# A change to a kernel

A Trainium2 kernel in raw Bass. Each change is traced through the code before it is run; then its result is given, and at the end why.

## The inputs

From the reference program:

~~~python
kernel_name = 'mk_audio_tower_d1_tok_audfeat1024_r4_018d99'
~~~

The reference program's inputs, by name, type and shape:

~~~text
x: float32 [64, 125, 64]
L0_tok_w_temporal: float32 [64, 1, 32]
L0_tok_w_proj: float32 [256, 64]
L0_tok_b_proj: float32 [256]
L0_tok_ln_gamma: float32 [256]
L0_tok_ln_beta: float32 [256]
L0_attn_W_qkv: float32 [16, 256, 48]
L0_attn_W_out: float32 [16, 16, 256]
L0_ffn_gate_w: float32 [256, 8]
L0_ffn_Wu: float32 [8, 256, 64]
L0_ffn_Wv: float32 [8, 256, 64]
L0_ffn_Wo: float32 [8, 64, 256]
~~~

## The kernel

This version passes the check below. Parts that the changes do not touch are left out, as marked.

~~~python
from contextlib import ExitStack
import concourse.bass as bass
from concourse import mybir
B, T, C = 64, 125, 64
S, D = 24, 256
NH, HD = 16, 16
E, R = 8, 64
TAPS, STRIDE, GPAD = 32, 4, 4
EPS = 1e-5
G = 4
BG = B // G
TOK = BG * S
NJ = TOK // 128
SG = S // NJ
Q4 = BG // 4
NF = E * R // 128
NP = 4 + NJ
T4 = 4
SPAN = STRIDE * T4 * (S // T4 - 1)
K_DVE, K_ACT = 4, 3
K_POOL = 8 - K_DVE - K_ACT
PAD = 8
# ... lines 23 to 25 left out
ALU = mybir.AluOpType
ACT = mybir.ActivationFunctionType
X = mybir.AxisListType.X
def build(nc, x_in, band_in, taps_in, wproj_in, gamma_in, beta_in, wqkv_in, wout_in, gate_in, wup_in, wdown_in,
          constf_in, constb_in, out, v_scratch, o_scratch):
    with ExitStack() as ctx:
        def sb(name, shape, dt=F32):
            return ctx.enter_context(nc.sbuf_tensor(name, shape, dt))
        def sem(name):
            return ctx.enter_context(nc.semaphore(name))
        bank = [ctx.enter_context(nc.psum_tensor(f"bank{i}", [128, 512], F32)) for i in range(8)]
# ... lines 37 to 40 left out
        wproj = sb("wproj", [C + 1, D])
# ... lines 42 to 45 left out
        gate = sb("gate", [128, 2, E])
        wup = sb("wup", [128, 2, 2 * E * R])
        wdown = sb("wdown", [128, NF, D])
# ... lines 49 to 55 left out
        ones = sb("ones", [128, 128])
        neghalf = sb("neghalf", [128, NJ])
        toep = sb("toep", [T, C, S])
        y_b = sb("y_b", [B, C, S])
        yT = sb("yT", [C + 1, G, NJ, SG, BG])
        wsum = sb("wsum", [128, D])
        h_raw = sb("h_raw", [128, NJ, D])
        h_cent = sb("h_cent", [128, NJ, D])
        hres = sb("hres", [128, G * NJ, D])
        z1 = sb("z1", [128, NJ, D])
        zT = sb("zT", [128, 2, TOK])
        stats = [sb(f"stats{i}", [128, NJ, 6]) for i in range(3)]
        meanvar = [sb(f"meanvar{i}", [128, NJ, 2]) for i in range(3)]
# ... lines 69 to 83 left out
        z2 = sb("z2", [128, NJ, D])
        z2T = sb("z2T", [128, 2, TOK])
        logitT = sb("logitT", [E, TOK])
        logits = sb("logits", [128, NJ, E])
# ... lines 88 to 101 left out
        sT = sb("sT", [128, NF, TOK])
        out_sb = sb("out_sb", [128, NJ, D])
# ... lines 104 to 115 left out
        pe_proj, pe_h, pe_zT = sem("pe_proj"), sem("pe_h"), sem("pe_zT")
        pe_z2T, pe_logit, pe_logits = sem("pe_z2T"), sem("pe_logit"), sem("pe_logits")
        pe_up, pe_score, pe_wbc = sem("pe_up"), sem("pe_score"), sem("pe_wbc")
        pe_pT, pe_o, pe_y = sem("pe_pT"), sem("pe_o"), sem("pe_y")
        act_toep, act_yb, act_yT, act_wsum = sem("act_toep"), sem("act_yb"), sem("act_yT"), sem("act_wsum")
        act_kexp, act_wexp = sem("act_kexp"), sem("act_wexp")
        act_proj, act_h, act_zT = sem("act_proj"), sem("act_h"), sem("act_zT")
        act_z2T, act_logit, act_egap = sem("act_z2T"), sem("act_logit"), sem("act_egap")
        act_tanh, act_exp, act_pT = sem("act_tanh"), sem("act_exp"), sem("act_pT")
        dve_ones, dve_taps = sem("dve_ones"), sem("dve_taps")
        dve_toep, dve_yb, dve_yT, dve_kexp = sem("dve_toep"), sem("dve_yb"), sem("dve_yT"), sem("dve_kexp")
        dve_cent, dve_h1 = sem("dve_cent"), sem("dve_h1")
        dve_stats = [sem(f"dve_stats{i}") for i in range(3)]
        dve_mv = [sem(f"dve_mv{i}") for i in range(3)]
        dve_z1, dve_rw, dve_h2, dve_z2 = sem("dve_z1"), sem("dve_rw"), sem("dve_h2"), sem("dve_z2")
        dve_logits, dve_top, dve_topi, dve_topf = sem("dve_logits"), sem("dve_top"), sem("dve_topi"), sem("dve_topf")
# ... lines 132 to 134 left out
        dve_max, dve_sub, dve_sum, dve_rsum, dve_o, dve_y = (
            sem("dve_max"), sem("dve_sub"), sem("dve_sum"), sem("dve_rsum"), sem("dve_o"), sem("dve_y"))
        pool_zero, pool_kexp = sem("pool_zero"), sem("pool_kexp")
        pool_var = [sem(f"pool_var{i}") for i in range(3)]
        pool_rstd = [sem(f"pool_rstd{i}") for i in range(3)]
        N_ZERO = 3
        def y_rows(k, m):
            rows = bank[YT_BANK[k]][0:C, m * NJ * B:(m + 1) * NJ * B]
            return (yT[0:C, :, :, 2 * k + m, :].rearrange("c g j b -> c j g b"),
                    rows.rearrange("c (j g b) -> c j g b", j=NJ, g=G))
        YT_BANK = [0, 1, 2, 5]
        block = ctx.enter_context(nc.Block())
        @block.sync
        def _(sp):
            for k in range(T4):
                sp.dma_start(taps_rep[k * TAPS:(k + 1) * TAPS, :], taps_in).then_inc(ld_small, 16)
            sp.dma_start(band[:, :], band_in).then_inc(ld_small, 16)
            for i in range(4):
                q = C // 8
                sp.dma_start(x_sb[:, i * q:(i + 1) * q, :, :], x_in[:, i * q:(i + 1) * q, :, :]
                             ).then_inc(ld_x[i], 16)
            sp.dma_start(wup[:, :, :], wup_in.rearrange("(c p) n -> p c n", p=128)).then_inc(ld_ffn, 16)
            sp.dma_start(wdown[:, :, :], wdown_in.rearrange("(c p) n -> p c n", p=128)).then_inc(ld_ffn, 16)
            sp.dma_start(gate[:, :, :], gate_in.rearrange("(c p) n -> p c n", p=128)).then_inc(ld_ffn, 16)
            def attend(g):
                sp.wait_ge(act_proj, NP * (g + 1))
                if g >= 1:
                    sp.wait_ge(v_loaded, 64 * g)
                sp.dma_start(v_scratch.rearrange("j p d -> p j d"), v_sb[:, :, :]).then_inc(v_stored, 16)
                sp.wait_ge(v_stored, 16 * (g + 1))
                sp.wait_ge(pool_zero, N_ZERO)
                if g >= 1:
                    sp.wait_ge(pe_o, Q4 * g)
                rows = v_scratch.rearrange("j p d -> (j p) d").rearrange("(b k) (n c) -> k b n c", k=S, n=4)
                for n in range(4):
                    sp.dma_start(vdiag[n * S:(n + 1) * S, :, n, :, :].rearrange("k b g h -> k b (g h)"),
                                 rows[:, :, n, :]).then_inc(v_loaded, 16)
                for u in range(Q4):
                    sp.wait_ge(dve_o, Q4 * g + u + 1)
                    if g >= 1 and u == 0:
                        sp.wait_ge(r_loaded, 16 * SG * g)
                    sp.dma_start(o_scratch[u], o_sb[:, u, :, :].rearrange("p h n -> p (h n)")).then_inc(o_stored, 16)
                sp.wait_ge(o_stored, 64 * (g + 1))
                if g >= 1:
                    sp.wait_ge(dve_rw, g)
                for k in range(SG):
                    src = bass.AP(tensor=o_scratch.tensor, offset=o_scratch.offset + k * NJ * NH,
                                  ap=[[32 * D, BG], [S * NH, D // NH], [1, NJ * NH]])
                    sp.dma_start(r_sb[k * BG:(k + 1) * BG, :, :, :].rearrange("p d j n -> p d (j n)"), src
                                 ).then_inc(r_loaded, 16)
            def store(c):
                sp.wait_ge(dve_y, NJ * (c + 1))
                dst = out[c * BG:(c + 1) * BG].rearrange("b (s j) d -> s b (j d)", j=NJ)
                sp.dma_start(dst, out_sb[:, :, :].rearrange("p j d -> p (j d)")).then_inc(out_stored, 16)
            for i in range(G + 1):
                if i < G:
                    attend(i)
                if i >= 1:
                    store(i - 1)
            sp.wait_ge(out_stored, 16 * G)
        @block.gpsimd
        def _(pool):
            pool.memset(vdiag[:, :, :, :, :], 0.0).then_inc(pool_zero, 1)
            pool.memset(qT[:, :, TOK:TOK + PAD], 0.0).then_inc(pool_zero, 1)
            pool.memset(neghalf[:, :], -0.5).then_inc(pool_zero, 1)
            pool.wait_ge(pool_zero, N_ZERO)
            pool.wait_ge(ld_const, 32)
            def rsqrt(k, n):
                pool.wait_ge(dve_mv[k], NJ * (n + 1))
                pool.tensor_scalar(vareps[k][:, :], meanvar[k][:, :, 1], EPS, None, ALU.add).then_inc(pool_var[k], 1)
                pool.wait_ge(pool_var[k], n + 1)
                pool.tensor_tensor(rstd[k][:, :], vareps[k][:, :], neghalf[:, :], ALU.pow).then_inc(pool_rstd[k], 1)
            def expand_keys(g, half):
                pool.wait_ge(act_proj, NP * g + half + 1)
                if g >= 1 and half == 0:
                    pool.wait_ge(pe_score, Q4 * g)
                for n in range(K_DVE + K_ACT, 8):
                    pool.tensor_scalar(kexp[:, half, n, :], kT[:, half, :], headsel[:, n:n + 1], None, ALU.mult
                                       ).then_inc(pool_kexp, 1)
            rsqrt(0, 0)
            rsqrt(1, 0)
            for i in range(G + 1):
                if i >= 1:
                    rsqrt(2, i - 1)
                if i < G:
                    expand_keys(i, 0)
                    expand_keys(i, 1)
                if i + 1 < G:
                    rsqrt(0, i + 1)
                    rsqrt(1, i + 1)
        @block.scalar
        def _(act):
            act.dma_start(constf[:, :], constf_in).then_inc(ld_const, 16)
            act.dma_start(constb[:, :], constb_in).then_inc(ld_const, 16)
            act.dma_start(wproj[:, :], wproj_in).then_inc(ld_front, 16)
            act.dma_start(gamma[:, :], gamma_in.partition_broadcast(128)).then_inc(ld_front, 16)
            act.dma_start(beta[:, :], beta_in.partition_broadcast(128)).then_inc(ld_front, 16)
# ... lines 232 to 241 left out
            for k in range(0, 4, 2):
                act.wait_ge(pe_yT, k + 1)
                for m in range(2):
                    act.copy(*y_rows(k, m)).then_inc(act_yT, 1)
            def copy_wsum():
                act.wait_ge(pe_wsum, 1)
                act.copy(wsum[:, :], bank[5][:, 0:D]).then_inc(act_wsum, 1)
            NJ1 = NP - 3
            def project(g):
                for k in range(NP):
                    act.wait_ge(pe_proj, NP * g + k + 1)
                    p = bank[k % 2]
                    if k < 2:
                        if g >= 1 and k == 0:
                            act.wait_ge(pool_kexp, 2 * K_POOL * g)
                            act.wait_ge(dve_kexp, 2 * K_DVE * g)
                        ins = act.copy(kT[:, k, :], p[:, 0:TOK])
                    elif k < 4:
                        if g >= 1:
                            act.wait_ge(pe_score, Q4 * g)
                        ins = act.mul(qT[:, k - 2, 0:TOK], p[:, 0:TOK], HD ** -0.5)
                    else:
                        if g >= 1:
                            act.wait_ge(v_stored, 16 * g)
                        ins = act.copy(v_sb[:, k - 4, :], p[:, 0:D])
                    ins.then_inc(act_proj, 1)
                    if k >= 3:
                        act.wait_ge(ld_const, 32)
                        act.wait_ge(act_proj, NP * g + 2)
                        for m in range(2 * K_ACT * (k - 3) // NJ1, 2 * K_ACT * (k - 2) // NJ1):
                            half, n = m // K_ACT, K_DVE + m % K_ACT
                            act.activation(kexp[:, half, n, :], kT[:, half, :], ACT.Copy,
                                           scale=headsel[:, n:n + 1]).then_inc(act_kexp, 1)
            def front_h(n):
                for j in range(NJ):
                    act.wait_ge(pe_h, NJ * n + j + 1)
                    if n >= 1:
                        act.wait_ge(dve_cent, NJ * n)
                    act.copy(h_raw[:, j, :], bank[6 + j % 2][:, 0:D]).then_inc(act_h, 1)
            def front_zT(n):
                if n >= 1:
                    act.wait_ge(pe_proj, NP * n)
                for k in range(2):
                    act.wait_ge(pe_zT, 2 * n + k + 1)
                    act.copy(zT[:, k, 0:TOK].rearrange("p (b s j) -> p j s b", b=BG, j=NJ),
                             bank[7 - k][:, 0:TOK].rearrange("p (j s b) -> p j s b", j=NJ, s=SG)
                             ).then_inc(act_zT, 1)
            def feed_z2T(c):
                for k in range(2):
                    act.wait_ge(pe_z2T, 2 * c + k + 1)
                    if c >= 1:
                        act.wait_ge(pe_up, 8 * c)
                    act.copy(z2T[:, k, :], bank[7 - k][:, 0:TOK]).then_inc(act_z2T, 1)
                act.wait_ge(pe_logit, c + 1)
                act.copy(logitT[:, :], bank[7][0:E, 0:TOK]).then_inc(act_logit, 1)
            def tanh(c, j):
                act.wait_ge(pe_up, 8 * c + 2 * j + 1)
                if j >= 2:
                    act.wait_ge(dve_up, 8 * c + 2 * j - 3)
                act.activation(th[:, j % 2, :], bank[0][:, 0:TOK], ACT.Tanh, scale=0.5).then_inc(act_tanh, 1)
            def exp_gap(c):
                act.wait_ge(dve_gap, c + 1)
                act.activation(egap[:, :], gap[:, :], ACT.Exp).then_inc(act_egap, 1)
            def expand_weights(c):
                act.wait_ge(dve_wt, c + 1)
                if c >= 1:
                    act.wait_ge(pe_wbc, NF * c)
                act.copy(wexp[:, :, :, :], wt[:, :, :].unsqueeze(3).to_broadcast([128, NJ, E, R])
                         ).then_inc(act_wexp, 1)
            def exp_scores(g, u):
                act.wait_ge(dve_sub, Q4 * g + u + 1)
                act.activation(probs[:, u, :], probs[:, u, :], ACT.Exp).then_inc(act_exp, 1)
            def evac_pT(g, u):
                act.wait_ge(pe_pT, Q4 * g + u + 1)
                if g >= 1 and u == 0:
                    act.wait_ge(pe_o, Q4 * g)
                act.copy(pT[:, u, :, :], bank[4][0:4 * S, :].rearrange("p (n q) -> p n q", n=4)
                         ).then_inc(act_pT, 1)
            front_h(0)
            front_zT(0)
            for i in range(G + 1):
                attend, feed = i < G, i >= 1
                if attend:
                    project(i)
                if i == 0:
                    copy_wsum()
                if i + 1 < G:
                    front_h(i + 1)
                if attend:
                    exp_scores(i, 0)
                if feed:
                    feed_z2T(i - 1)
                if attend:
                    exp_scores(i, 1)
                if feed:
                    tanh(i - 1, 0)
                if attend:
                    evac_pT(i, 0)
                    exp_scores(i, 2)
                if feed:
                    exp_gap(i - 1)
                    tanh(i - 1, 1)
                if attend:
                    evac_pT(i, 1)
                    exp_scores(i, 3)
                if feed:
                    tanh(i - 1, 2)
                if attend:
                    evac_pT(i, 2)
                    evac_pT(i, 3)
                if feed:
                    expand_weights(i - 1)
                    tanh(i - 1, 3)
                if i + 1 < G:
                    front_zT(i + 1)
        @block.vector
        def _(dve):
            dve.memset(taps[:, :, :], 0.0).then_inc(dve_ones, 1)
            dve.memset(ones[:, :], 1.0).then_inc(dve_ones, 1)
            dve.memset(yT[C:C + 1, :, :, :, :], 1.0).then_inc(dve_ones, 1)
            dve.wait_ge(ld_small, 16 * (1 + T4))
            dve.wait_ge(dve_ones, 1)
# ... lines 364 to 372 left out
            for k in range(1, 4, 2):
                dve.wait_ge(pe_yT, k + 1)
                for m in range(2):
                    dve.tensor_copy(*y_rows(k, m)).then_inc(dve_yT, 1)
            def layer_stats(k, n, src):
                for j in range(NJ):
                    dve.bn_stats(stats[k][:, j, :], src(j)).then_inc(dve_stats[k], 1)
                for j in range(NJ):
                    dve.wait_ge(dve_stats[k], NJ * n + j + 1)
                    dve.bn_aggr(meanvar[k][:, j, :], stats[k][:, j, :]).then_inc(dve_mv[k], 1)
            def normalise(k, n, dst, src, done):
                dve.wait_ge(pool_rstd[k], n + 1)
                for j in range(NJ):
                    dve.tensor_scalar(dst(j), src(j), meanvar[k][:, j, 0:1], rstd[k][:, j:j + 1],
                                      ALU.subtract, ALU.mult).then_inc(done, 1)
            def front_stats(n):
                dve.wait_ge(act_h, NJ * (n + 1))
                layer_stats(0, n, lambda j: h_raw[:, j, :])
                dve.wait_ge(dve_mv[0], NJ * (n + 1))
                for j in range(NJ):
                    dve.scalar_tensor_tensor(out=h_cent[:, j, :], in0=h_raw[:, j, :], scalar=meanvar[0][:, j, 0:1],
                                             in1=gamma[:, :], op0=ALU.subtract, op1=ALU.mult).then_inc(dve_cent, 1)
            def front_affine(n):
                dve.wait_ge(pool_rstd[0], n + 1)
                dve.wait_ge(dve_cent, NJ * (n + 1))
                for j in range(NJ):
                    dve.scalar_tensor_tensor(out=hres[:, NJ * n + j, :], in0=h_cent[:, j, :],
                                             scalar=rstd[0][:, j:j + 1], in1=beta[:, :], op0=ALU.mult, op1=ALU.add
                                             ).then_inc(dve_h1, 1)
                dve.wait_ge(dve_h1, NJ * (n + 1))
                layer_stats(1, n, lambda j: hres[:, NJ * n + j, :])
            def front_norm2(n):
                if n >= 1:
                    dve.wait_ge(pe_zT, 2 * n)
                normalise(1, n, lambda j: z1[:, j, :], lambda j: hres[:, NJ * n + j, :], dve_z1)
            def expand_keys(g):
                for half in range(2):
                    dve.wait_ge(act_proj, NP * g + half + 1)
                    if g >= 1 and half == 0:
                        dve.wait_ge(pe_score, Q4 * g)
                    for n in range(K_DVE):
                        dve.tensor_scalar(kexp[:, half, n, :], kT[:, half, :], headsel[:, n:n + 1], None, ALU.mult
                                          ).then_inc(dve_kexp, 1)
            def feed_residual(c):
                dve.wait_ge(r_loaded, 16 * SG * (c + 1))
                dve.tensor_tensor(rw[:, :, :].rearrange("p j (n d) -> p j n d", n=NH),
                                  r_sb[:, :, :, :].rearrange("p d j n -> p j n d"),
                                  wsum[:, :].rearrange("p (n d) -> p n d", n=NH).unsqueeze(1)
                                  .to_broadcast([128, NJ, NH, D // NH]), ALU.mult).then_inc(dve_rw, 1)
                dve.wait_ge(dve_rw, c + 1)
                h = hres[:, NJ * c:NJ * c + NJ, :]
                dve.tensor_tensor(h, h, rw[:, :, :], ALU.add).then_inc(dve_h2, 1)
                dve.wait_ge(dve_h2, c + 1)
                layer_stats(2, c, lambda j: hres[:, NJ * c + j, :])
            def feed_norm(c):
                if c >= 1:
                    dve.wait_ge(pe_z2T, 2 * c)
                normalise(2, c, lambda j: z2[:, j, :], lambda j: hres[:, NJ * c + j, :], dve_z2)
            def feed_gate(c):
                dve.wait_ge(pe_logits, c + 1)
                dve.tensor_copy(logits[:, :, :], bank[6][:, 0:NJ * E].rearrange("p (j e) -> p j e", j=NJ)
                                ).then_inc(dve_logits, 1)
                dve.wait_ge(dve_logits, c + 1)
                for j in range(NJ):
                    dve.max(top[:, j, :], logits[:, j, :]).then_inc(dve_top, 1)
                dve.wait_ge(dve_top, NJ * (c + 1))
                dve.tensor_tensor(gap[:, :], top[:, :, 1], top[:, :, 0], ALU.subtract).then_inc(dve_gap, 1)
                for j in range(NJ):
                    dve.max_index(topi[:, j, :], top[:, j, :], logits[:, j, :]).then_inc(dve_topi, 1)
                dve.wait_ge(dve_topi, NJ * (c + 1))
                dve.tensor_copy(topf[:, :, :], topi[:, :, :]).then_inc(dve_topf, 1)
            def feed_weights(c):
                dve.wait_ge(act_egap, c + 1)
                dve.tensor_scalar(egap1[:, :], egap[:, :], 1.0, 2.0, ALU.add, ALU.mult).then_inc(dve_e1, 1)
                dve.wait_ge(dve_e1, c + 1)
                dve.reciprocal(w_first[:, :], egap1[:, :]).then_inc(dve_w1, 1)
                dve.wait_ge(dve_w1, c + 1)
                dve.tensor_tensor(w_second[:, :], egap[:, :], w_first[:, :], ALU.mult).then_inc(dve_w2, 1)
                dve.wait_ge(dve_topf, c + 1)
                dve.wait_ge(dve_w2, c + 1)
                for j in range(NJ):
                    dve.tensor_scalar(wa[:, j, :], iota, topf[:, j, 0:1], w_first[:, j:j + 1],
                                      ALU.is_equal, ALU.mult).then_inc(dve_wab, 1)
                    dve.tensor_scalar(wb[:, j, :], iota, topf[:, j, 1:2], w_second[:, j:j + 1],
                                      ALU.is_equal, ALU.mult).then_inc(dve_wab, 1)
                dve.wait_ge(dve_wab, 2 * NJ * (c + 1))
                if c >= 1:
                    dve.wait_ge(act_wexp, c)
                dve.tensor_tensor(wt[:, :, :], wa[:, :, :], wb[:, :, :], ALU.add).then_inc(dve_wt, 1)
            def feed_gated(c, j):
                dve.wait_ge(act_tanh, NF * c + j + 1)
                dve.scalar_tensor_tensor(out=ug[:, j % 2, :], in0=th[:, j % 2, :], scalar=1.0,
                                         in1=bank[0][:, 0:TOK], op0=ALU.add, op1=ALU.mult).then_inc(dve_up, 1)
                dve.wait_ge(dve_up, 8 * c + 2 * j + 1)
                dve.wait_ge(pe_up, 8 * c + 2 * j + 2)
                if c >= 1:
                    dve.wait_ge(pe_y, NJ * c)
                dve.tensor_tensor(sT[:, j, :], ug[:, j % 2, :], bank[1][:, 0:TOK], ALU.mult).then_inc(dve_up, 1)
            def feed_scale(c, j):
                dve.wait_ge(pe_wbc, NF * c + j + 1)
                dve.wait_ge(dve_up, 8 * c + 2 * j + 2)
                dve.tensor_tensor(sT[:, j, :], sT[:, j, :], bank[2 + j % 2][:, 0:TOK], ALU.mult).then_inc(dve_s, 1)
            def feed_out(c):
                if c >= 1:
                    dve.wait_ge(out_stored, 16 * c)
                for j in range(NJ):
                    dve.wait_ge(pe_y, NJ * c + j + 1)
                    dve.tensor_tensor(out_sb[:, j, :], bank[7 - j % 2][:, 0:D], hres[:, NJ * c + j, :], ALU.add
                                      ).then_inc(dve_y, 1)
            def shift_scores(g, u):
                if g >= 1 and u == 0:
                    dve.wait_ge(pe_pT, Q4 * g)
                sc = bank[2 + u % 2][:, 0:NH * S].rearrange("p (n k) -> p n k", n=NH)
                dve.wait_ge(pe_score, Q4 * g + u + 1)
                dve.tensor_reduce(smax[:, u, :], sc, X, ALU.max).then_inc(dve_max, 1)
                dve.wait_ge(dve_max, Q4 * g + u + 1)
                dve.tensor_tensor(probs[:, u, :].rearrange("p (n k) -> p n k", n=NH), sc,
                                  smax[:, u, :].unsqueeze(2).to_broadcast([128, NH, S]), ALU.subtract
                                  ).then_inc(dve_sub, 1)
            def sum_probs(g, u):
                dve.wait_ge(act_exp, Q4 * g + u + 1)
                dve.tensor_reduce(ssum[:, u, :], probs[:, u, :].rearrange("p (n k) -> p n k", n=NH), X, ALU.add
                                  ).then_inc(dve_sum, 1)
                dve.wait_ge(dve_sum, Q4 * g + u + 1)
                dve.reciprocal(rsum[:, u, :], ssum[:, u, :]).then_inc(dve_rsum, 1)
            def scale_out(g, u):
                dve.wait_ge(dve_rsum, Q4 * g + u + 1)
                if g >= 1 and u == 0:
                    dve.wait_ge(o_stored, 64 * g)
                dve.wait_ge(pe_o, Q4 * g + u + 1)
                dve.tensor_tensor(o_sb[:, u, :, :].rearrange("p h n -> p n h"),
                                  bank[5][:, 0:D].rearrange("p (n h) -> p n h", n=NH),
                                  rsum[:, u, :].unsqueeze(2).to_broadcast([128, NH, HD]), ALU.mult
                                  ).then_inc(dve_o, 1)
            dve.wait_ge(ld_front, 80)
            front_stats(0)
# ... lines 509 to 511 left out
            for i in range(G + 1):
                attend, front, feed = i < G, i + 1 < G, i >= 1
                if i == 1:
                    dve.wait_ge(act_wsum, 1)
                if feed:
                    feed_residual(i - 1)
                if attend:
                    expand_keys(i)
                if feed:
                    feed_norm(i - 1)
                if front:
                    front_stats(i + 1)
                if attend:
                    shift_scores(i, 0)
                    shift_scores(i, 1)
                if feed:
                    feed_gated(i - 1, 0)
                if attend:
                    sum_probs(i, 0)
                    shift_scores(i, 2)
                if feed:
                    feed_gate(i - 1)
                    feed_gated(i - 1, 1)
                if attend:
                    scale_out(i, 0)
                    shift_scores(i, 3)
                if feed:
                    feed_weights(i - 1)
                if attend:
                    sum_probs(i, 1)
                if front:
                    front_affine(i + 1)
                if feed:
                    feed_gated(i - 1, 2)
                if attend:
                    scale_out(i, 1)
                    sum_probs(i, 2)
                    sum_probs(i, 3)
                    scale_out(i, 2)
                    scale_out(i, 3)
                if front:
                    front_norm2(i + 1)
                if feed:
                    feed_gated(i - 1, 3)
                    for j in range(NF):
                        feed_scale(i - 1, j)
                    feed_out(i - 1)
        @block.tensor
        def _(pe):
            mm = pe.matmul
            pe.wait_ge(ld_small, 16 * (1 + T4))
            pe.wait_ge(dve_taps, T4)
# ... lines 564 to 590 left out
            def sum_wout():
                for k in range(2):
                    last = mm(bank[5][:, 0:D], ones[:, :], wout[:, k, :], start=(k == 0), stop=(k == 1))
                last.then_inc(pe_wsum, 1)
            def front_h(n):
                if n == 0:
                    pe.wait_ge(act_yT, 4)
                    pe.wait_ge(dve_yT, 4)
                    pe.wait_ge(dve_ones, 3)
                for j in range(NJ):
                    if j == 2:
                        pe.wait_ge(act_h, NJ * n + 1)
                    elif n >= 3:
                        pe.wait_ge(dve_y, NJ * (n - 3) + 2 + j)
                    elif n >= 1:
                        pe.wait_ge(act_zT, 2 * n)
                    mm(bank[6 + j % 2][:, 0:D], yT[:, n, j, :, :].rearrange("c s b -> c (s b)"), wproj[:, :],
                       start=True, stop=True).then_inc(pe_h, 1)
            def front_zT(n):
                pe.wait_ge(dve_z1, NJ * (n + 1))
                pe.wait_ge(act_h, NJ * (n + 1))
                if n >= 2:
                    pe.wait_ge(act_logit, n - 1)
                    pe.wait_ge(dve_logits, n - 1)
                for k in range(2):
                    for j in range(NJ):
                        last = pe.transpose(bank[7 - k][:, 128 * j:128 * j + 128], z1[:, j, 128 * k:128 * k + 128],
                                            ident)
                    last.then_inc(pe_zT, 1)
            def project(g):
                pe.wait_ge(act_zT, 2 * (g + 1))
                for k in range(NP):
                    if k >= 2:
                        pe.wait_ge(act_proj, NP * g + k - 1)
                    elif g == 1:
                        pe.wait_ge(act_proj, NP * g - k)
                    elif g >= 2:
                        pe.wait_ge(dve_up, 8 * (g - 1) - 1 + k)
                    for d in range(2):
                        if k < 4:
                            last = mm(bank[k % 2][:, 0:TOK], wqkv[:, d, 128 * k:128 * k + 128], zT[:, d, :],
                                      start=(d == 0), stop=(d == 1))
                        else:
                            last = mm(bank[k % 2][:, 0:D], zT[:, d, (k - 4) * 128:(k - 3) * 128],
                                      wqkv[:, d, 2 * D:3 * D], start=(d == 0), stop=(d == 1))
                    last.then_inc(pe_proj, 1)
            def scores(g, u):
                if u == 0:
                    pe.wait_ge(dve_kexp, 2 * K_DVE * (g + 1))
                    pe.wait_ge(act_kexp, 2 * K_ACT * (g + 1))
                    pe.wait_ge(pool_kexp, 2 * K_POOL * (g + 1))
                    pe.wait_ge(pool_zero, N_ZERO)
                    pe.wait_ge(act_proj, NP * g + 4)
                if u >= 2:
                    pe.wait_ge(dve_sub, Q4 * g + u - 1)
                elif g >= 2:
                    pe.wait_ge(dve_s, NF * (g - 1) - 1 + u)
                elif g == 1:
                    pe.wait_ge(dve_sub, Q4 * (g - 1) + 3 + u)
                mm(bank[2 + u % 2][:, 0:NH * S], identb, causal, start=True, stop=True)
                for k in range(2):
                    for b4 in range(4):
                        b = 4 * u + b4
                        last = mm(bank[2 + u % 2][32 * b4:32 * b4 + 32, 192 * k:192 * k + 192],
                                  qT[:, k, b * S:b * S + 32], kexp[:, k, :, b * S:(b + 1) * S],
                                  start=False, stop=True, skip_group_check=True, tile_position=(0, 32 * b4))
                last.then_inc(pe_score, 1)
            def transpose_probs(g, u):
                pe.wait_ge(act_exp, Q4 * g + u + 1)
                if g >= 1 or u >= 1:
                    pe.wait_ge(act_pT, Q4 * g + u)
                for n in range(4):
                    last = pe.transpose(bank[4][0:4 * S, 128 * n:128 * n + 128],
                                        probs[:, u, 96 * n:96 * n + 96], ident)
                last.then_inc(pe_pT, 1)
            def attend_out(g, u):
                pe.wait_ge(act_pT, Q4 * g + u + 1)
                pe.wait_ge(v_loaded, 64 * (g + 1))
                if g >= 1 or u >= 1:
                    pe.wait_ge(dve_o, Q4 * g + u)
                else:
                    pe.wait_ge(act_wsum, 1)
                for n in range(4):
                    for b4 in range(4):
                        last = mm(bank[5][32 * b4:32 * b4 + 32, 64 * n:64 * n + 64],
                                  pT[:, u, n, 32 * b4:32 * b4 + 32], vdiag[:, 4 * u + b4, :, n, :],
                                  start=True, stop=True, tile_position=(0, 32 * b4))
                last.then_inc(pe_o, 1)
            def feed_z2T(c):
                pe.wait_ge(dve_z2, NJ * (c + 1))
                if c + 2 < G:
                    pe.wait_ge(act_h, NJ * (c + 3))
                else:
                    pe.wait_ge(dve_y, NJ * c)
                for k in range(2):
                    for j in range(NJ):
                        last = pe.transpose(bank[7 - k][:, 128 * j:128 * j + 128], z2[:, j, 128 * k:128 * k + 128],
                                            ident)
                    last.then_inc(pe_z2T, 1)
                pe.wait_ge(act_z2T, 2 * (c + 1))
                for k in range(2):
                    last = mm(bank[7][0:E, 0:TOK], gate[:, k, :], z2T[:, k, :], start=(k == 0), stop=(k == 1))
                last.then_inc(pe_logit, 1)
            def feed_logits(c):
                pe.wait_ge(act_logit, c + 1)
                for j in range(NJ):
                    last = pe.transpose(bank[6][:, E * j:E * j + E], logitT[:, 128 * j:128 * j + 128],
                                        ident[0:E, 0:E])
                last.then_inc(pe_logits, 1)
            def feed_up(c, j):
                for m in range(2):
                    if j >= 1:
                        pe.wait_ge(dve_up, 8 * c + 2 * j + m - 1)
                    elif c + 1 < G:
                        pe.wait_ge(act_proj, NP * (c + 2) - m)
                    else:
                        pe.wait_ge(dve_up, 8 * c - 1 + m)
                    for k in range(2):
                        col = m * E * R + 128 * j
                        last = mm(bank[m][:, 0:TOK], wup[:, k, col:col + 128], z2T[:, k, :],
                                  start=(k == 0), stop=(k == 1))
                    last.then_inc(pe_up, 1)
            def feed_spread(c, j):
                pe.wait_ge(act_wexp, c + 1)
                if j >= 2:
                    pe.wait_ge(dve_s, NF * c + j - 1)
                elif c + 1 < G:
                    pe.wait_ge(dve_sub, Q4 * (c + 1) + 3 + j)
                else:
                    pe.wait_ge(dve_s, NF * c - 1 + j)
                for m in range(NJ):
                    last = pe.transpose(bank[2 + j % 2][:, 128 * m:128 * m + 128],
                                        wexp[:, m, 2 * j:2 * j + 2, :].rearrange("p e r -> p (e r)"), ident)
                last.then_inc(pe_wbc, 1)
            def feed_down(c):
                pe.wait_ge(dve_s, NF * (c + 1))
                for j in range(NJ):
                    if j == 2:
                        pe.wait_ge(dve_y, NJ * c + 1)
                    elif c + 2 < G:
                        pe.wait_ge(act_zT, 2 * (c + 2) + 1 + j)
                    for k in range(NF):
                        last = mm(bank[7 - j % 2][:, 0:D], sT[:, k, 128 * j:128 * j + 128], wdown[:, k, :],
                                  start=(k == 0), stop=(k == NF - 1))
                    last.then_inc(pe_y, 1)
            pe.wait_ge(ld_front, 80)
            front_h(0)
            sum_wout()
            front_zT(0)
            pe.wait_ge(ld_qkv, 16)
            for i in range(G + 1):
                attend, front, feed = i < G, i + 1 < G, i >= 1
                if attend:
                    project(i)
                if front:
                    front_h(i + 1)
                if attend:
                    scores(i, 0)
                    scores(i, 1)
                if i == 1:
                    pe.wait_ge(ld_ffn, 48)
                if feed:
                    feed_z2T(i - 1)
                    feed_up(i - 1, 0)
                if attend:
                    transpose_probs(i, 0)
                    scores(i, 2)
                if feed:
                    feed_logits(i - 1)
                    feed_up(i - 1, 1)
# ... lines 761 to 763 left out
                    scores(i, 3)
                if feed:
                    feed_up(i - 1, 2)
                if attend:
                    attend_out(i, 1)
                    transpose_probs(i, 2)
                    attend_out(i, 2)
                    transpose_probs(i, 3)
                    attend_out(i, 3)
                if feed:
                    feed_up(i - 1, 3)
                    for j in range(NF):
                        feed_spread(i - 1, j)
                if front:
                    front_zT(i + 1)
                if feed:
                    feed_down(i - 1)
def shape_constants(np):
    size = 2 * GPAD + 1
# ... lines 783 to 806 left out
def kernel(**inputs):
# ... lines 808 to 833 left out
    feed, args = {}, []
    for name, v in arrays.items():
        v = np.ascontiguousarray(v)
        feed[f"in_{name}"] = v
        args.append(nc.dram_tensor(f"in_{name}", v.shape, mb.dt.from_np(v.dtype), kind="ExternalInput").ap())
    args.append(nc.dram_tensor("out_0", (B, S, D), F32, kind="ExternalOutput").ap())
    args.append(nc.dram_tensor("v_scratch", (NJ, 128, D), F32).ap())
    args.append(nc.dram_tensor("o_scratch", (Q4, 128, D), F32).ap())
# ... lines 842 to 845 left out
~~~

## The check

Each version is built for the chip and then run in the instruction-level simulator with its race detector on. The run must end, and the outputs must be finite and agree with the reference within bounds. A version can fail by a data race, a semaphore race, a deadlock, NaN or inf, wrong values, a read of memory that it has not written, or a refusal by the build. The simulator fills memory that was never written with NaN and refuses most reads of bytes that still belong to an earlier tile. The race detector takes semaphore waits and drains, with what follows from them, as order. Queue order serves between TensorE's matmuls and transposes, except in the row-tile case below; on another engine it does not order a compute instruction's write after an earlier compute instruction's read, whatever the distance. It also counts as data races, when nothing orders them, two engines on one PSUM bank and 32-partition quadrant, reads included; two matmuls from different row tiles of one tiling mode into one bank and quadrant; and two Pool instructions in which different Q7 cores both read or both write the same 16 partitions, the cores being counted from each operand's start partition. A wait on an engine's compute instruction covers its earlier compute instructions. Most reads of SBUF or PSUM bytes last written under another tensor's name are refused, padding included.

## Change 1, to the kernel above

~~~diff
--- before.py
+++ after.py
@@ -59,7 +59,6 @@
         y_b = sb("y_b", [B, C, S])
         yT = sb("yT", [C + 1, G, NJ, SG, BG])
         wsum = sb("wsum", [128, D])
-        h_raw = sb("h_raw", [128, NJ, D])
         h_cent = sb("h_cent", [128, NJ, D])
         hres = sb("hres", [128, G * NJ, D])
         z1 = sb("z1", [128, NJ, D])
@@ -119,7 +118,7 @@
         pe_pT, pe_o, pe_y = sem("pe_pT"), sem("pe_o"), sem("pe_y")
         act_toep, act_yb, act_yT, act_wsum = sem("act_toep"), sem("act_yb"), sem("act_yT"), sem("act_wsum")
         act_kexp, act_wexp = sem("act_kexp"), sem("act_wexp")
-        act_proj, act_h, act_zT = sem("act_proj"), sem("act_h"), sem("act_zT")
+        act_proj, act_zT = sem("act_proj"), sem("act_zT")
         act_z2T, act_logit, act_egap = sem("act_z2T"), sem("act_logit"), sem("act_egap")
         act_tanh, act_exp, act_pT = sem("act_tanh"), sem("act_exp"), sem("act_pT")
         dve_ones, dve_taps = sem("dve_ones"), sem("dve_taps")
@@ -138,6 +137,8 @@
         pool_var = [sem(f"pool_var{i}") for i in range(3)]
         pool_rstd = [sem(f"pool_rstd{i}") for i in range(3)]
         N_ZERO = 3
+        def row_tile(j):
+            return bank[6 + j // 2][:, (j % 2) * D:(j % 2 + 1) * D]
         def y_rows(k, m):
             rows = bank[YT_BANK[k]][0:C, m * NJ * B:(m + 1) * NJ * B]
             return (yT[0:C, :, :, 2 * k + m, :].rearrange("c g j b -> c j g b"),
@@ -272,28 +273,23 @@
                             half, n = m // K_ACT, K_DVE + m % K_ACT
                             act.activation(kexp[:, half, n, :], kT[:, half, :], ACT.Copy,
                                            scale=headsel[:, n:n + 1]).then_inc(act_kexp, 1)
-            def front_h(n):
-                for j in range(NJ):
-                    act.wait_ge(pe_h, NJ * n + j + 1)
-                    if n >= 1:
-                        act.wait_ge(dve_cent, NJ * n)
-                    act.copy(h_raw[:, j, :], bank[6 + j % 2][:, 0:D]).then_inc(act_h, 1)
             def front_zT(n):
                 if n >= 1:
                     act.wait_ge(pe_proj, NP * n)
                 for k in range(2):
                     act.wait_ge(pe_zT, 2 * n + k + 1)
                     act.copy(zT[:, k, 0:TOK].rearrange("p (b s j) -> p j s b", b=BG, j=NJ),
-                             bank[7 - k][:, 0:TOK].rearrange("p (j s b) -> p j s b", j=NJ, s=SG)
+                             bank[4 + k][:, 0:TOK].rearrange("p (j s b) -> p j s b", j=NJ, s=SG)
                              ).then_inc(act_zT, 1)
             def feed_z2T(c):
                 for k in range(2):
                     act.wait_ge(pe_z2T, 2 * c + k + 1)
                     if c >= 1:
                         act.wait_ge(pe_up, 8 * c)
-                    act.copy(z2T[:, k, :], bank[7 - k][:, 0:TOK]).then_inc(act_z2T, 1)
+                    act.copy(z2T[:, k, :], bank[4 + k][:, 0:TOK]).then_inc(act_z2T, 1)
+            def feed_logit(c):
                 act.wait_ge(pe_logit, c + 1)
-                act.copy(logitT[:, :], bank[7][0:E, 0:TOK]).then_inc(act_logit, 1)
+                act.copy(logitT[:, :], bank[5][0:E, 0:TOK]).then_inc(act_logit, 1)
             def tanh(c, j):
                 act.wait_ge(pe_up, 8 * c + 2 * j + 1)
                 if j >= 2:
@@ -317,30 +313,28 @@
                     act.wait_ge(pe_o, Q4 * g)
                 act.copy(pT[:, u, :, :], bank[4][0:4 * S, :].rearrange("p (n q) -> p n q", n=4)
                          ).then_inc(act_pT, 1)
-            front_h(0)
+            copy_wsum()
             front_zT(0)
             for i in range(G + 1):
                 attend, feed = i < G, i >= 1
                 if attend:
                     project(i)
-                if i == 0:
-                    copy_wsum()
-                if i + 1 < G:
-                    front_h(i + 1)
                 if attend:
                     exp_scores(i, 0)
                 if feed:
                     feed_z2T(i - 1)
-                if attend:
+                    if attend:
+                        exp_scores(i, 1)
+                    feed_logit(i - 1)
+                    tanh(i - 1, 0)
+                elif attend:
                     exp_scores(i, 1)
-                if feed:
-                    tanh(i - 1, 0)
                 if attend:
                     evac_pT(i, 0)
                     exp_scores(i, 2)
                 if feed:
+                    tanh(i - 1, 1)
                     exp_gap(i - 1)
-                    tanh(i - 1, 1)
                 if attend:
                     evac_pT(i, 1)
                     exp_scores(i, 3)
@@ -348,10 +342,11 @@
                     tanh(i - 1, 2)
                 if attend:
                     evac_pT(i, 2)
-                    evac_pT(i, 3)
                 if feed:
                     expand_weights(i - 1)
                     tanh(i - 1, 3)
+                if attend:
+                    evac_pT(i, 3)
                 if i + 1 < G:
                     front_zT(i + 1)
         @block.vector
@@ -386,11 +381,11 @@
                     dve.tensor_scalar(dst(j), src(j), meanvar[k][:, j, 0:1], rstd[k][:, j:j + 1],
                                       ALU.subtract, ALU.mult).then_inc(done, 1)
             def front_stats(n):
-                dve.wait_ge(act_h, NJ * (n + 1))
-                layer_stats(0, n, lambda j: h_raw[:, j, :])
+                dve.wait_ge(pe_h, NJ * (n + 1))
+                layer_stats(0, n, row_tile)
                 dve.wait_ge(dve_mv[0], NJ * (n + 1))
                 for j in range(NJ):
-                    dve.scalar_tensor_tensor(out=h_cent[:, j, :], in0=h_raw[:, j, :], scalar=meanvar[0][:, j, 0:1],
+                    dve.scalar_tensor_tensor(out=h_cent[:, j, :], in0=row_tile(j), scalar=meanvar[0][:, j, 0:1],
                                              in1=gamma[:, :], op0=ALU.subtract, op1=ALU.mult).then_inc(dve_cent, 1)
             def front_affine(n):
                 dve.wait_ge(pool_rstd[0], n + 1)
@@ -430,7 +425,7 @@
                 normalise(2, c, lambda j: z2[:, j, :], lambda j: hres[:, NJ * c + j, :], dve_z2)
             def feed_gate(c):
                 dve.wait_ge(pe_logits, c + 1)
-                dve.tensor_copy(logits[:, :, :], bank[6][:, 0:NJ * E].rearrange("p (j e) -> p j e", j=NJ)
+                dve.tensor_copy(logits[:, :, :], bank[5][:, 0:NJ * E].rearrange("p (j e) -> p j e", j=NJ)
                                 ).then_inc(dve_logits, 1)
                 dve.wait_ge(dve_logits, c + 1)
                 for j in range(NJ):
@@ -475,9 +470,9 @@
             def feed_out(c):
                 if c >= 1:
                     dve.wait_ge(out_stored, 16 * c)
-                for j in range(NJ):
-                    dve.wait_ge(pe_y, NJ * c + j + 1)
-                    dve.tensor_tensor(out_sb[:, j, :], bank[7 - j % 2][:, 0:D], hres[:, NJ * c + j, :], ALU.add
+                for j in (2, 0, 1):
+                    dve.wait_ge(pe_y, NJ * c + (1 if j == 2 else NJ))
+                    dve.tensor_tensor(out_sb[:, j, :], row_tile(j), hres[:, NJ * c + j, :], ALU.add
                                       ).then_inc(dve_y, 1)
             def shift_scores(g, u):
                 if g >= 1 and u == 0:
@@ -519,11 +514,11 @@
                     expand_keys(i)
                 if feed:
                     feed_norm(i - 1)
+                if attend:
+                    shift_scores(i, 0)
+                    shift_scores(i, 1)
                 if front:
                     front_stats(i + 1)
-                if attend:
-                    shift_scores(i, 0)
-                    shift_scores(i, 1)
                 if feed:
                     feed_gated(i - 1, 0)
                 if attend:
@@ -537,24 +532,28 @@
                     shift_scores(i, 3)
                 if feed:
                     feed_weights(i - 1)
+                    feed_gated(i - 1, 2)
                 if attend:
                     sum_probs(i, 1)
+                    scale_out(i, 1)
                 if front:
                     front_affine(i + 1)
                 if feed:
-                    feed_gated(i - 1, 2)
-                if attend:
-                    scale_out(i, 1)
+                    feed_gated(i - 1, 3)
+                if attend:
                     sum_probs(i, 2)
+                    scale_out(i, 2)
                     sum_probs(i, 3)
-                    scale_out(i, 2)
-                    scale_out(i, 3)
                 if front:
                     front_norm2(i + 1)
                 if feed:
-                    feed_gated(i - 1, 3)
-                    for j in range(NF):
-                        feed_scale(i - 1, j)
+                    feed_scale(i - 1, 0)
+                    feed_scale(i - 1, 1)
+                if attend:
+                    scale_out(i, 3)
+                if feed:
+                    feed_scale(i - 1, 2)
+                    feed_scale(i - 1, 3)
                     feed_out(i - 1)
         @block.tensor
         def _(pe):
@@ -597,29 +596,28 @@
                     pe.wait_ge(act_yT, 4)
                     pe.wait_ge(dve_yT, 4)
                     pe.wait_ge(dve_ones, 3)
-                for j in range(NJ):
-                    if j == 2:
-                        pe.wait_ge(act_h, NJ * n + 1)
-                    elif n >= 3:
-                        pe.wait_ge(dve_y, NJ * (n - 3) + 2 + j)
-                    elif n >= 1:
-                        pe.wait_ge(act_zT, 2 * n)
-                    mm(bank[6 + j % 2][:, 0:D], yT[:, n, j, :, :].rearrange("c s b -> c (s b)"), wproj[:, :],
+                if n >= 3:
+                    pe.wait_ge(dve_y, NJ * (n - 2))
+                elif n >= 1:
+                    pe.wait_ge(dve_cent, NJ * n)
+                for j in range(NJ):
+                    mm(row_tile(j), yT[:, n, j, :, :].rearrange("c s b -> c (s b)"), wproj[:, :],
                        start=True, stop=True).then_inc(pe_h, 1)
             def front_zT(n):
                 pe.wait_ge(dve_z1, NJ * (n + 1))
-                pe.wait_ge(act_h, NJ * (n + 1))
-                if n >= 2:
-                    pe.wait_ge(act_logit, n - 1)
-                    pe.wait_ge(dve_logits, n - 1)
+                if n >= 1:
+                    pe.wait_ge(act_pT, Q4 * n)
+                    pe.wait_ge(dve_o, Q4 * n)
+                else:
+                    pe.wait_ge(act_wsum, 1)
                 for k in range(2):
                     for j in range(NJ):
-                        last = pe.transpose(bank[7 - k][:, 128 * j:128 * j + 128], z1[:, j, 128 * k:128 * k + 128],
+                        last = pe.transpose(bank[4 + k][:, 128 * j:128 * j + 128], z1[:, j, 128 * k:128 * k + 128],
                                             ident)
                     last.then_inc(pe_zT, 1)
-            def project(g):
+            def project(g, parts):
                 pe.wait_ge(act_zT, 2 * (g + 1))
-                for k in range(NP):
+                for k in parts:
                     if k >= 2:
                         pe.wait_ge(act_proj, NP * g + k - 1)
                     elif g == 1:
@@ -657,8 +655,12 @@
                 last.then_inc(pe_score, 1)
             def transpose_probs(g, u):
                 pe.wait_ge(act_exp, Q4 * g + u + 1)
-                if g >= 1 or u >= 1:
+                if u >= 1:
                     pe.wait_ge(act_pT, Q4 * g + u)
+                elif g >= 1:
+                    pe.wait_ge(act_z2T, 2 * g)
+                else:
+                    pe.wait_ge(act_zT, 2)
                 for n in range(4):
                     last = pe.transpose(bank[4][0:4 * S, 128 * n:128 * n + 128],
                                         probs[:, u, 96 * n:96 * n + 96], ident)
@@ -666,10 +668,12 @@
             def attend_out(g, u):
                 pe.wait_ge(act_pT, Q4 * g + u + 1)
                 pe.wait_ge(v_loaded, 64 * (g + 1))
-                if g >= 1 or u >= 1:
+                if u >= 1:
                     pe.wait_ge(dve_o, Q4 * g + u)
+                elif g >= 1:
+                    pe.wait_ge(dve_logits, g)
                 else:
-                    pe.wait_ge(act_wsum, 1)
+                    pe.wait_ge(act_zT, 2)
                 for n in range(4):
                     for b4 in range(4):
                         last = mm(bank[5][32 * b4:32 * b4 + 32, 64 * n:64 * n + 64],
@@ -678,23 +682,25 @@
                 last.then_inc(pe_o, 1)
             def feed_z2T(c):
                 pe.wait_ge(dve_z2, NJ * (c + 1))
-                if c + 2 < G:
-                    pe.wait_ge(act_h, NJ * (c + 3))
+                if c + 1 < G:
+                    pe.wait_ge(act_zT, 2 * (c + 2))
                 else:
-                    pe.wait_ge(dve_y, NJ * c)
+                    pe.wait_ge(act_pT, Q4 * G)
+                    pe.wait_ge(dve_o, Q4 * G)
                 for k in range(2):
                     for j in range(NJ):
-                        last = pe.transpose(bank[7 - k][:, 128 * j:128 * j + 128], z2[:, j, 128 * k:128 * k + 128],
+                        last = pe.transpose(bank[4 + k][:, 128 * j:128 * j + 128], z2[:, j, 128 * k:128 * k + 128],
                                             ident)
                     last.then_inc(pe_z2T, 1)
+            def feed_logit(c):
                 pe.wait_ge(act_z2T, 2 * (c + 1))
                 for k in range(2):
-                    last = mm(bank[7][0:E, 0:TOK], gate[:, k, :], z2T[:, k, :], start=(k == 0), stop=(k == 1))
+                    last = mm(bank[5][0:E, 0:TOK], gate[:, k, :], z2T[:, k, :], start=(k == 0), stop=(k == 1))
                 last.then_inc(pe_logit, 1)
             def feed_logits(c):
                 pe.wait_ge(act_logit, c + 1)
                 for j in range(NJ):
-                    last = pe.transpose(bank[6][:, E * j:E * j + E], logitT[:, 128 * j:128 * j + 128],
+                    last = pe.transpose(bank[5][:, E * j:E * j + E], logitT[:, 128 * j:128 * j + 128],
                                         ident[0:E, 0:E])
                 last.then_inc(pe_logits, 1)
             def feed_up(c, j):
@@ -724,13 +730,13 @@
                 last.then_inc(pe_wbc, 1)
             def feed_down(c):
                 pe.wait_ge(dve_s, NF * (c + 1))
-                for j in range(NJ):
-                    if j == 2:
-                        pe.wait_ge(dve_y, NJ * c + 1)
-                    elif c + 2 < G:
-                        pe.wait_ge(act_zT, 2 * (c + 2) + 1 + j)
+                if c + 2 < G:
+                    pe.wait_ge(dve_cent, NJ * (c + 3))
+                elif c >= 1:
+                    pe.wait_ge(dve_y, NJ * c)
+                for j in (2, 0, 1):
                     for k in range(NF):
-                        last = mm(bank[7 - j % 2][:, 0:D], sT[:, k, 128 * j:128 * j + 128], wdown[:, k, :],
+                        last = mm(row_tile(j), sT[:, k, 128 * j:128 * j + 128], wdown[:, k, :],
                                   start=(k == 0), stop=(k == NF - 1))
                     last.then_inc(pe_y, 1)
             pe.wait_ge(ld_front, 80)
@@ -741,16 +747,20 @@
             for i in range(G + 1):
                 attend, front, feed = i < G, i + 1 < G, i >= 1
                 if attend:
-                    project(i)
+                    project(i, range(4))
                 if front:
                     front_h(i + 1)
                 if attend:
+                    project(i, range(4, NP))
                     scores(i, 0)
-                    scores(i, 1)
                 if i == 1:
                     pe.wait_ge(ld_ffn, 48)
                 if feed:
                     feed_z2T(i - 1)
+                if attend:
+                    scores(i, 1)
+                if feed:
+                    feed_logit(i - 1)
                     feed_up(i - 1, 0)
                 if attend:
                     transpose_probs(i, 0)
@@ -767,13 +777,19 @@
                 if attend:
                     attend_out(i, 1)
                     transpose_probs(i, 2)
+                if feed:
+                    feed_up(i - 1, 3)
+                if attend:
                     attend_out(i, 2)
                     transpose_probs(i, 3)
+                if feed:
+                    feed_spread(i - 1, 0)
+                    feed_spread(i - 1, 1)
+                if attend:
                     attend_out(i, 3)
                 if feed:
-                    feed_up(i - 1, 3)
-                    for j in range(NF):
-                        feed_spread(i - 1, j)
+                    feed_spread(i - 1, 2)
+                    feed_spread(i - 1, 3)
                 if front:
                     front_zT(i + 1)
                 if feed:
~~~

### Trace

1. The diff, hunk by hunk.
- `h_raw` and `act_h` are removed.
- `row_tile(j)` is added: j=0 is `bank[6][:, 0:256]`, j=1 is `bank[6][:, 256:512]`, j=2 is `bank[7][:, 0:256]`.
- ACT: `front_h` goes. `front_zT` and `feed_z2T` read `bank[4 + k]`, and the new `feed_logit` reads bank 5.
- ACT schedule: `copy_wsum` comes first; `tanh`, `exp_gap` and `evac_pT(i, 3)` move.
- DVE: `front_stats` waits `pe_h` and reads `row_tile`. `feed_gate` reads bank 5. `feed_out` runs j = 2, 0, 1. The schedule is reordered.
- PE: `front_h` and `feed_down` write `row_tile`. `front_zT` and `feed_z2T` write banks 4 and 5; `feed_logit` and `feed_logits` write bank 5. Waits are replaced, `project` is split and the schedule is reordered.

Constants: TOK=384, NJ=3, Q4=4, NF=4, NP=7, G=4, D=256. Lines 232-241, 364-372, 509-511, 564-590 and 761-763 are left out.

2. Waits lost with ACT `front_h`: `pe_h`, which DVE now takes as `NJ * (n + 1)`, and `dve_cent`, which guarded `h_raw` only. Every printed use of `act_h` is deleted.

3. New operands. `bn_stats` and `scalar_tensor_tensor` read fp32 PSUM on VectorE. The Trainium skill, "PSUM — Partial Sum Buffer", gives VectorE PSUM reads with at most one PSUM tensor input per instruction. Here `in0` is PSUM, while `gamma` and the scalar are SBUF. Each matmul output is 256 columns inside one bank.

4. Do two groups in bank 6 spoil each other? In `front_h` each matmul has `start=True, stop=True`. The same page says a first matmul clears written-bits and not data, so tile 0 stays readable. In `feed_down`, j=0 finishes k=0..3 before j=1 starts, and the page states that matmuls complete in program order. No group is open when the next one clears bits.

5. Banks 6 and 7 in time.
- `front_h(0)`, then `front_stats(0)` after `pe_h` 3, whose last reads raise `dve_cent` to 3.
- `front_h(1)` waits `dve_cent` 3, and `front_h(2)` waits 6.
- In i=1, `feed_down(0)` waits `dve_cent` 9, which is the end of `front_stats(2)`. `feed_out(0)` brings `dve_y` to 3.
- `front_h(3)` waits `dve_y` 3, and `feed_down(1)` waits `dve_cent` 12.
- `feed_down(2)` waits `dve_y` 6, and `feed_down(3)` waits 9.

Does `feed_out` collide with the running matmuls? j=2 waits `pe_y` 3c+1, the first increment, which is now the bank 7 group, while PE goes on in bank 6. j=0 and j=1 wait 3c+3. All remaining `dve_y` waits are multiples of 3, so the new order of j does not affect them.

6. Bank 4.
- `front_zT(0)` waits `act_wsum` 1. `front_h(0)` has already waited `act_yT` 4 and `dve_yT` 4, which cover earlier ACT and DVE reads.
- `transpose_probs(0,0)` waits `act_zT` 2, and u≥1 waits `act_pT` u.
- `front_zT(1)` waits `act_pT` 4.
- `feed_z2T(0)` waits `act_zT` 4, the count after ACT `front_zT(1)`.
- `transpose_probs(1,0)` waits `act_z2T` 2.
- For i=3: `feed_z2T(2)` waits `act_zT` 8 and `transpose_probs(3,0)` waits `act_z2T` 6.
- For i=4: `feed_z2T(3)` waits `act_pT` 16.

`evac_pT` reads `[0:96, 0:512]`, all written by the four transposes.

7. Bank 5. From `sum_wout` on, the users in turn are `sum_wout`, `copy_wsum` (`pe_wsum`) and `front_zT(0)` (`act_wsum`), then `attend_out(0,0)` (`act_zT` 2) and u≥1 (`dve_o` 4g+u). `front_zT(n)` waits `dve_o` 4n, and `feed_z2T(c)` waits `act_zT` 2(c+2). `feed_logit` waits `act_z2T` 2(c+1), `feed_logits` waits `act_logit` c+1, and the DVE copy waits `pe_logits`. `attend_out(g,0)` waits `dve_logits` g, which is `feed_gate(g-1)`. On the last trip `feed_z2T(3)` waits `dve_o` 16. The logit matmul and the logit transposes now share a bank, with `act_logit` between them.

8. Is there a cycle? Middle trip i=2, c=1, g=2:
- PE `project` k=0..3, then `front_h(3)` (met in i=1), k=4..6, and `scores(2,0)` after the key expansions. DVE reaches `expand_keys` after `feed_residual(1)`, which needs only SP `attend(1)`.
- `feed_z2T(1)` needs `feed_norm`, which stands before `shift_scores(2,0)`. `scores(2,1)` follows, releasing `shift_scores(2,1)` and `exp_scores(2,1)`.
- PE `feed_logit` needs ACT `feed_z2T`, which stands behind `exp_scores(2,0)` only. Then come `feed_up(1,0)`, `tanh 0` and `feed_gated 0`.
- `transpose_probs(2,0)`, `scores(2,2)`, `feed_logits` and `feed_up(1,1)` release `evac_pT 0`, `shift 2`, `exp 2`, `tanh 1`, `feed_gate`, `exp_gap` and `feed_gated 1`.
- `scale_out(2,0)` needs `attend_out(2,0)`, which the printed PE schedule does not show. Its waits (`act_pT` 9, `v_loaded` 192, `dve_logits` 2) are all raised before DVE reaches that point.
- `scores 3`, `shift 3`, `feed_weights`, `feed_up 2` (`dve_up` 11, 12), `evac 1`, `exp 3`, `tanh 2`, `feed_gated 2`, `attend_out 1`, `scale_out 1`.
- `front_affine(3)` needs Pool `rsqrt(0,3)`, which `front_stats(3)` released earlier.
- `transpose_probs 2`, `feed_up 3`, `evac 2`, `expand_weights`, `tanh 3`, `feed_gated 3`, `attend_out 2`, `scale_out 2`, `transpose_probs 3`, `evac 3`.
- `feed_spread` 0 and 1, `feed_scale` 0 and 1, `attend_out 3`, `scale_out 3`, spreads 2 and 3, `front_zT(3)`, `feed_down`, `feed_out`.

Each wait names something already released. Trips 0 and 4 drop halves of this chain. In the prologue `sum_wout` precedes `front_zT(0)` on PE, so `act_wsum` arrives.

9. Counts after the reorder. Within these semaphores the increments keep their order: `dve_rsum` and `dve_o` by u, `dve_up`, `dve_s`, `act_tanh` and `pe_wbc` by j, `pe_proj` by k. Every compute semaphore has one incrementing engine. For banks 2 and 3, `feed_spread(1,0)` waits `dve_sub` 11, which is `shift_scores(2,2)` on bank 2. `scores(3,0)` waits `dve_s` 7, which is `feed_scale(1,2)` on bank 2.

10. SBUF write-after-read.
- `h_cent`: the `dve_h1` wait in `front_affine(n-1)` covers its reads.
- `meanvar[0]` and `stats[0]`: the `pool_rstd[0]`, `dve_cent` and `dve_mv[0]` waits.
- `logitT`: `pe_logit` c+1 covers the earlier `feed_logits(c-1)`.
- `z2T`: `pe_up` 8c. `zT`: `pe_proj` 7n.
- `rsum[u]`: `sum_probs` waits `act_exp`, which follows `dve_sub` of a DVE instruction later than the previous group's `scale_out`.
- `egap`: `dve_gap` c+1 covers `feed_weights(c-1)`.
- `pT`: `pe_o` 4g. `sT`: `pe_y` 3c. `out_sb`: `out_stored` 16c.

SBUF use shrinks.

11. Forecast. No race, cycle, unwritten read or illegal operand came out of the printed lines, and the values read from `row_tile` equal those formerly copied to `h_raw`. The riskiest new access is `attend_out(g,0)` writing bank 5 after DVE's read of the logits, closed by `pe.wait_ge(dve_logits, g)`. Next is `feed_down` over `front_stats`, closed by `pe.wait_ge(dve_cent, NJ * (c + 3))`. The version is expected to pass.

Verdict before the run: it passes the check (chance of passing: 85 in 100).

### Result

The version passed the check.

## Why change 1 passed

A near version failed with a data race:

~~~text
PsumBankConflict: PSUM bank conflict (core 0): DVE READ(bank6) and the earlier PE WRITE(bank6) both use PSUM bank 6, partitions 0-31, and nothing orders them: the earlier instruction is PE instruction #494 and engine DVE is only synchronized with PE instructions through #490.
Prior Instruction I-1955 :  PE Matmult out=[dt.float32@bank6_set+256:[[512, 128], [1, 256]]] in=[dt.float32@wdown_set+768:[[1024, 128], [1, 256]], dt.float32@sT_set+1280:[[1536, 128], [1, 128]]] start_tensor_calc=False stop_tensor_calc=True tile_size=(128, 128) tile_position=(0, 0)  update:S[pe_y]++1
[cut]
~~~

From that version to this one:

~~~diff
--- before.py
+++ after.py
@@ -471,6 +471,6 @@
                 if c >= 1:
                     dve.wait_ge(out_stored, 16 * c)
-                for j in range(NJ):
-                    dve.wait_ge(pe_y, NJ * c + j + 1)
+                for j in (2, 0, 1):
+                    dve.wait_ge(pe_y, NJ * c + (1 if j == 2 else NJ))
                     dve.tensor_tensor(out_sb[:, j, :], row_tile(j), hres[:, NJ * c + j, :], ALU.add
                                       ).then_inc(dve_y, 1)
@@ -735,5 +735,5 @@
                 elif c >= 1:
                     pe.wait_ge(dve_y, NJ * c)
-                for j in range(NJ):
+                for j in (2, 0, 1):
                     for k in range(NF):
                         last = mm(row_tile(j), sT[:, k, 128 * j:128 * j + 128], wdown[:, k, :],
~~~

The easiest place to break is the new `row_tile`, which puts two tiles in one bank: j=0 at `bank[6][:, 0:256]`, j=1 at `bank[6][:, 256:512]`. The rule, from the check and from the Trainium skill, "PSUM — Partial Sum Buffer", is that two engines on one bank and quadrant collide even at different addresses.

The near version ran `for j in range(NJ)` with `dve.wait_ge(pe_y, NJ * c + j + 1)`. VectorE's read of tile 0 then waited only for the j=0 group, while TensorE was writing tile 1. The message agrees: the write goes to `bank6_set+256`, reads `wdown_set+768` (k=3) and raises `pe_y`. VectorE was synchronized through #490, four matmuls before #494, which is one group of NF=4. The reader is likely the `tensor_tensor` in `feed_out`. In the original kernel `bank[7 - j % 2]` alternated banks and `feed_down` waited `dve_y` for `NJ * c + 1` before j=2, which returns to the bank of j=0, so that same wait sufficed.

Here `dve.wait_ge(pe_y, NJ * c + (1 if j == 2 else NJ))` holds both bank 6 reads until all three groups are done. The early wait is safe because `feed_down` runs `for j in (2, 0, 1)`, so the first increment belongs to bank 7. `front_stats` likewise waits `pe_h` for `NJ * (n + 1)`. A chip run of either version: not run; the skill page measured such collisions as errors on trn2.

The trace in hindsight. Step 5 decided it: it found that `pe_y` 3c+1 is the bank 7 group and that j=0 and j=1 wait 3c+3. Step 11 named other accesses as riskiest; the near version broke at the `feed_out` read.

One sentence of step 8 claims too much: `v_loaded` 192 is a DMA count that no printed VectorE wait follows, so it need not be raised before VectorE reaches `scale_out(2,0)`. It waits for nothing that VectorE does later, so no cycle follows.

Step 8 rested on left-out lines for `attend_out(g,0)`, and also for `transpose_probs(g,1)`, which `evac_pT 1` needs and which it did not flag. Its closing remark on the prologue passed over left-out VectorE lines. Step 6 leaned on left-out lines for early uses of bank 4. The pass settles, in the simulator only, that these lines bring no cycle or race and that `bn_stats` on PSUM builds.

To carry over. When a change packs two matmul outputs into one PSUM bank, check that each reader's wait covers every matmul group written to that bank and quadrant, not only the group of its own columns, unless TensorE waits for that read before it writes the group. When the producer's loop is reordered, recount which group each semaphore value stands for.
